# A change to a kernel

A Trainium2 kernel in raw Bass. Each change is traced through the code before it is run; then its result is given, and at the end why.

## The inputs

From the reference program:

~~~python
kernel_name = 'mk_xattn_seq_d1_seqx_r2_ba63a2'
_drawn_inputs = setup_inputs
def setup_inputs(seed: int=0):
    np.random.seed(seed)
    _w = jnp.asarray
    def _rec_inputs():
        import jax
        import jax.numpy as jnp
        _rk = jax.random.key(seed)
        x = -0.0003929 + 0.9999 * jax.random.normal(jax.random.fold_in(_rk, 1), (16, 512, 512), jnp.float32)
        _lenS = 512 - jax.random.randint(jax.random.fold_in(_rk, 7), (16,), 0, max(1, 512 // 4) + 1, jnp.int32)
        _lenS2 = 77 - jax.random.randint(jax.random.fold_in(_rk, 8), (16,), 0, max(1, 77 // 4) + 1, jnp.int32)
        _ctx_1024P = jax.random.normal(jax.random.fold_in(_rk, 11), (16, 16, 512), jnp.float32)
        _ctx_1024c = jax.random.dirichlet(jax.random.fold_in(_rk, 511), 0.3 * jnp.ones((16,), jnp.float32), (16, 77))
        _ctx_1024t = jnp.einsum('bsk,bkd->bsd', _ctx_1024c, _ctx_1024P)
        _ctx_1024t = _ctx_1024t * jax.lax.rsqrt(jnp.mean(jnp.square(_ctx_1024t)) + 1e-12) * 0.953939
        ctx_1024 = 2.81802e-05 + 1.00001 * (_ctx_1024t + 0.3 * jax.random.normal(jax.random.fold_in(_rk, 611), (16, 77, 512), jnp.float32))
        _validS = jnp.arange(512)[None, :] < _lenS[:, None]
        _validS2 = jnp.arange(77)[None, :] < _lenS2[:, None]
        _causal = jnp.tril(jnp.ones((512, 512), dtype=bool))
        mask_BxS_ff1 = jnp.where(jnp.ones((16, 512), dtype=bool), 1.0, 0.0).astype(jnp.float32)
        return (x, ctx_1024, mask_BxS_ff1)
    x, ctx_1024, mask_BxS_ff1 = _rec_inputs()
    def _L0_xattn_setup():
        import jax, jax.numpy as jnp
        import numpy as np
        B, L, D = (8, 1024, 512)
        key = jax.random.key(seed)
        ks = jax.random.split(key, 12)
        s = 1.0 / np.sqrt(D)
        return {'q': jax.random.normal(ks[0], (B, L, D), jnp.float32), 'k': jax.random.normal(ks[1], (B, L, D), jnp.float32), 'v': jax.random.normal(ks[2], (B, L, D), jnp.float32), 'mask': jnp.ones((B, L), jnp.float32), 'Wq': jax.random.normal(ks[3], (D, D), jnp.float32) * s, 'bq': jnp.zeros((D,), jnp.float32), 'Wk': jax.random.normal(ks[4], (D, D), jnp.float32) * s, 'bk': jnp.zeros((D,), jnp.float32), 'Wv': jax.random.normal(ks[5], (D, D), jnp.float32) * s, 'bv': jnp.zeros((D,), jnp.float32), 'Wg': jax.random.normal(ks[6], (2 * D, D), jnp.float32) * (1.0 / np.sqrt(2 * D)), 'bg': jnp.zeros((D,), jnp.float32)}
    _L0_xattn_all = _L0_xattn_setup()
    _L0_xattn_in = {k: v for k, v in _L0_xattn_all.items() if k in ('Wq', 'bq', 'Wk', 'bk', 'Wv', 'bv', 'Wg', 'bg')}
    del _L0_xattn_all
    return {'x': x, 'ctx_1024': ctx_1024, 'mask_BxS_ff1': mask_BxS_ff1, 'L0_xattn_Wq': _L0_xattn_in['Wq'], 'L0_xattn_bq': _L0_xattn_in['bq'], 'L0_xattn_Wk': _L0_xattn_in['Wk'], 'L0_xattn_bk': _L0_xattn_in['bk'], 'L0_xattn_Wv': _L0_xattn_in['Wv'], 'L0_xattn_bv': _L0_xattn_in['bv'], 'L0_xattn_Wg': _L0_xattn_in['Wg'], 'L0_xattn_bg': _L0_xattn_in['bg']}
def setup_inputs(seed=0):
    import zlib
    import numpy as np
    out = dict(_drawn_inputs(seed))
    spreads = {'L0_xattn_bq': (0.0, 0.551),
     'L0_xattn_bk': (0.0, 0.8),
     'L0_xattn_bv': (0.0, 0.1),
     'L0_xattn_bg': (0.0, 0.654)}
    factors = {}
    for name, (base, spread) in spreads.items():
        noise = np.random.default_rng([zlib.crc32(name.encode()), seed]).standard_normal(out[name].shape)
        drawn = base * np.exp(spread * noise) if base else spread * noise
        out[name] = jnp.asarray(drawn.astype(out[name].dtype))
    for name, factor in factors.items():
        out[name] = (out[name] * factor).astype(out[name].dtype)
    return out
~~~

## The kernel

This version passes the check below. Parts that the changes do not touch are left out, as marked.

~~~python
from contextlib import ExitStack
import concourse.bass as bass
import concourse.mybir as mybir
from concourse.alu_op_type import AluOpType as ALU
F32 = mybir.dt.float32
F32R = mybir.dt.float32r
ACT = mybir.ActivationFunctionType
AX = mybir.AxisListType
P = 128
B, L, D = 16, 512, 512
S = 77
SP = S + 1
C = D // P
T = L // P
HI, LO = 0, 1
SCALE = float(D) ** -0.5
GB = 8
G = B // GB
GK = GB * SP
HB = GB // 2
HK = HB * SP
KT = -(-GK // P)
KROWS = [min(P, GK - k * P) for k in range(KT)]
LO_A = 45
LO_B = S - LO_A
K_A, K_B = S + LO_A, S + LO_B
NBANK = 4
# ... lines 28 to 34 stand in the diff
H_FIRST = 4 * C
def group_jobs():
# ... lines 37 to 48 stand in the diff
JOBS = group_jobs()
J_GROUP = len(JOBS)
SPLIT_KINDS = ("ctxT", "vT")
H_GROUP = sum(j[0] in SPLIT_KINDS for j in JOBS)
HI_NUMBER = {j: sum(i[0] in SPLIT_KINDS for i in JOBS[:n]) for n, j in enumerate(JOBS)}
NUMBER = {j: n for n, j in enumerate(JOBS)}
J_ALL = J_FIRST + G * J_GROUP
PRODUCTS = [(HI, HI), (HI, LO), (LO, HI)]
def build(nc, x, ctx_in, mask, wq, bq, wk, bk, wv, bv, wg, bg, out):
    with ExitStack() as es:
        def sb(name, shape, dt=F32):
            return es.enter_context(nc.sbuf_tensor(name, shape, dt))
        def sem(name):
            return es.enter_context(nc.semaphore(name))
        bank = [es.enter_context(nc.psum_tensor(f"bank{i}", [P, 512], F32)) for i in range(8)]
        gate_ps, attn_ps, turn_ps = bank[0:2], bank[2:4], bank[4:6]
        score_ps, turn_a_ps = bank[6], bank[7]
        turn_b_ps = score_ps
        sT_ps = turn_a_ps
        v_dram = nc.dram_tensor("v_scratch", [B * SP, 2, 2 * D], F32, kind="Internal").ap()
        W_HL = 2 * C * D
        XT_WORDS = 2 * C * L
        SLOTS = 5
        arena_r = sb("arena_r", [P, 2 * C * GK + SLOTS * W_HL + 2 * D + 2 * 2 * D], F32R)
        at = [0]
        def take(words):
            at[0] += words
            return arena_r[:, at[0] - words:at[0]]
        def split_w(words):
            return words.rearrange("p (s c n) -> p s c n", s=2, c=C)
        ctxT_w = take(2 * C * GK)
        slot = [take(W_HL) for _ in range(SLOTS)]
        vT = take(2 * D).rearrange("p (s c k) -> p s c k", s=2, c=C)
        v_st = take(2 * 2 * D).rearrange("p (s n) -> p s n", s=2)
        ctxT = ctxT_w.rearrange("p (s c b k) -> p s c b k", s=2, c=C, b=GB)
        wkT, wqT, g_s, wg1_s, wg2_s = (split_w(w) for w in slot)
# ... lines 85 to 91 stand in the diff
        mt_b = [sb(f"mt_b{i}", [P, 2, C, SP], F32R) for i in range(2)]
        rows_w = sb("rows_w", [P, 2, C * D])
        stage = [rows_w[:, i, :].rearrange("p (c n) -> p c n", c=C) for i in range(2)]
        x_rows = [rows_w[:, i, :].rearrange("p (t n) -> p t n", t=T) for i in range(2)]
        work = sb("work", [P, GB * D])
        ctx_rows = work[:, :].rearrange("p (b n) -> p b n", b=GB)
        out_sb = work[:, 0:T * D].rearrange("p (t n) -> p t n", t=T)
# ... lines 99 to 106 stand in the diff
        v_f, vg_f, bv_bc, btot = (small[:, i * D:(i + 1) * D] for i in range(4))
        o = 0
        soft = []
        for n in (T * S, T * S, T * S, T * K_A, T * K_B):
            soft.append(small[:, o:o + n].rearrange("p (t k) -> p t k", t=T))
# ... lines 112 to 122 stand in the diff
        vec = sb("vec", [P, B * T + C])
# ... lines 124 to 139 stand in the diff
        x_turned, xT_hi, xT_made = sem("x_turned"), sem("xT_hi"), sem("xT_made")
        sT_done, sT_made, scores_done = sem("sT_done"), sem("sT_made"), sem("scores_done")
        max_made, shift_made, exp_made = sem("max_made"), sem("shift_made"), sem("exp_made")
        sum_made, rinv_made, prob_made = sem("sum_made"), sem("rinv_made"), sem("prob_made")
        prob_hi, prob_split = sem("prob_hi"), sem("prob_split")
        prob_stacked_a, prob_stacked_b = sem("prob_stacked_a"), sem("prob_stacked_b")
        wa_turned, wb_turned, wTa_made, wTb_made = sem("wa_turned"), sem("wb_turned"), sem("wTa_made"), sem("wTb_made")
        gate_done, attn_done = sem("gate_done"), sem("attn_done")
        tanh_made, prod_made, out_made = sem("tanh_made"), sem("prod_made"), sem("out_made")
        stored = [sem(f"stored{t}") for t in range(T)]
        x_v = x.rearrange("b (t p) d -> b t p d", p=P)
        out_v = out.rearrange("b (t p) d -> b t p d", p=P)
        def w_rows(w):
            return w.rearrange("(c p) n -> p c n", p=P)
        def f32(ap):
            return ap.bitcast(F32)
        def past(eng, sem_, value):
            if not isinstance(value, int) or value > 0:
                eng.wait_ge(sem_, value)
        block = es.enter_context(nc.Block())
        @block.sync
        def _(sync):
            sync.dma_start(stage[0], w_rows(wq)).then_inc(wq_in, 16)
            sync.dma_start(vec_rows[0:B * T, :], mask.rearrange("b (t p) -> (b t) p", p=P)).then_inc(vec_in, 16)
            sync.dma_start(vec_rows[B * T:B * T + C, :], bq.rearrange("(c p) -> c p", p=P)).then_inc(vec_in, 16)
# ... lines 165 to 192 stand in the diff
                                       f32(v_st[0:KROWS[k], :, cols:cols + D])).then_inc(done, 16)
            def load_vext(b, i):
                r = b * SP
# ... lines 196 to 203 stand in the diff
            def batch(b, i, more):
                for t in range(T):
                    sync.wait_ge(out_made, b * T + (t + 1))
                    sync.dma_start(out_v[b, t], out_sb[:, t, :]).then_inc(stored[t], 16)
                    if more:
                        sync.dma_start(x_rows[i][:, t, :], x_v[b + 2, t]).then_inc(x_in[i][t], 16)
                if more:
                    sync.wait_ge(attn_done, b * T + T)
                    load_vext(b + 2, i)
            for i in range(2):
                batch(i, i, True)
            with sync.Fori(1, B // 2 - 1) as j:
                for i in range(2):
                    batch(2 * j + i, i, True)
            for i in range(2):
                batch(B - 2 + i, i, False)
            for t in range(T):
                sync.wait_ge(stored[t], 16 * B)
        @block.tensor
        def _(pe):
            def products(ps, lhs, rhs, sem_, inc=1):
                n, last = 0, None
                for c in range(C):
                    for s, m in PRODUCTS:
                        last = pe.matmul(ps, lhs(s, c), rhs(m, c), start=(n == 0), stop=(n == 3 * C - 1))
                        n += 1
                if sem_ is not None:
                    last.then_inc(sem_, inc)
            pe.wait_ge(ident_made, 1)
            pe.wait_ge(vec_in, 32)
            NV = B * T + C
            pe.transpose(bank[J_VEC][:, 0:NV], vec_rows[:, :], ident[0:NV, 0:NV]).then_inc(job_done, 1)
            for landed, raw, first in ((wq_in, stage[0], J_WQT), (wk_in, stage[1], J_WKT)):
                pe.wait_ge(landed, 16)
                for ec in range(C):
                    j = first + ec
                    if j >= NBANK:
                        pe.wait_ge(job_drained, j - NBANK + 1)
# ... lines 242 to 254 stand in the diff
                j = J_WQG + dc
                pe.wait_ge(job_drained, j - NBANK + 1)
                products(bank[j % NBANK][:, :], lambda s, c: wqT[:, s, c, dc * P:(dc + 1) * P],
                         lambda s, c: wg1_s[:, s, c, :], job_done)
            with pe.Fori(0, G) as g:
                base = g * J_GROUP + J_FIRST
                pe.wait_ge(ctx_in_s, g * 16 + 16)
# ... lines 262 to 277 stand in the diff
                    n = KROWS[k] if kind in ("v", "vT", "vg") else P
                    if kind == "ctxT":
                        for i in range(HB):
                            last = pe.transpose(ps[:, i * SP:i * SP + S], ctx_rows[0:S, h * HB + i, k * P:(k + 1) * P], ident[0:S, 0:S])
                        last.then_inc(job_done, 1)
# ... lines 283 to 290 stand in the diff
                        last.then_inc(job_done, 1)
                    elif kind == "v":
                        products(ps[0:n, :], lambda s, c: ctx_keys[:, s, c, k * P:k * P + n], lambda s, c: wv_s[:, s, c, :], job_done)
                    elif kind == "vg":
                        products(ps[0:n, :], lambda s, c: vT[:, s, c, 0:n], lambda s, c: wg2_s[:, s, c, :], job_done)
            def turn_x(i, t):
                for c in range(C):
                    last = pe.transpose(turn_ps[t % 2][:, c * P:(c + 1) * P], x_rows[i][:, t, c * P:(c + 1) * P], ident[:, :])
                last.then_inc(x_turned, 1)
            def scores_T(b, i):
                pe.wait_ge(xT_made, b * T + T)
                pe.wait_ge(mt_split, b + 1)
                products(sT_ps[0:S, :], lambda s, c: mt_b[i][:, s, c, 0:S], lambda s, c: xT[i][:, s, c, :], sT_done)
            def turn_scores(b):
                pe.wait_ge(sT_made, b + 1)
                for t in range(T):
                    last = pe.transpose(score_ps[:, t * S:(t + 1) * S], sT[:, t * P:(t + 1) * P], ident[0:S, 0:S])
                last.then_inc(scores_done, 1)
            def gate_main(i, t, chunks):
                q = slice(t * P, (t + 1) * P)
                for c in chunks:
                    for s, m in PRODUCTS:
                        pe.matmul(gate_ps[t % 2][:, :], xT[i][:, s, c, q], wqg[:, m, c, :],
                                  start=(c == 0 and (s, m) == PRODUCTS[0]), stop=False)
            def turn_probs(b):
# ... lines 316 to 318 left out
                for t in range(T):
                    last = pe.transpose(turn_a_ps[0:K_A, t * P:(t + 1) * P], w_a[:, t, :], ident[:, :])
                last.then_inc(wa_turned, 1)
                for t in range(T):
                    last = pe.transpose(turn_b_ps[0:K_B, t * P:(t + 1) * P], w_b[:, t, :], ident[:, :])
                last.then_inc(wb_turned, 1)
            def attend(b, i, t):
                q = slice(t * P, (t + 1) * P)
                for ps, cols, done in ((gate_ps[t % 2], slice(D, 2 * D), gate_done), (attn_ps[t % 2], slice(0, D), attn_done)):
                    first = done is attn_done
                    pe.matmul(ps[:, :], wT[0:K_A, 0, q], v_ext[i][0:K_A, 0, cols], start=first, stop=False)
                    pe.matmul(ps[:, :], wT[0:K_B, 1, q], v_ext[i][0:K_B, 1, cols], start=False, stop=True).then_inc(done, 1)
            def batch(b, half, i, more):
# ... lines 332 to 343 left out
                def turn_next(t):
                    if more:
# ... lines 346 to 350 left out
                past(pe, prod_made, b * T)
# ... lines 352 to 356 left out
                pe.wait_ge(prod_made, b * T + 1)
                attend(b, i, 2)
                if more:
# ... lines 360 to 362 left out
                if more:
                    turn_scores(b + 1)
                pe.wait_ge(prod_made, b * T + 2)
                attend(b, i, 3)
                if more:
                    pe.wait_ge(tanh_made, b * T + 3)
                    pe.wait_ge(prod_made, b * T + 3)
            for t in range(T):
                pe.wait_ge(x_in[0][t], 16)
                if t >= 2:
                    pe.wait_ge(xT_made, t - 1)
                turn_x(0, t)
                if t == 2:
                    pe.wait_ge(job_drained, J_ALL)
                    gate_main(0, 0, range(C))
            scores_T(0, 0)
            gate_main(0, 1, range(C))
            turn_scores(0)
            for i in range(2):
                batch(i, 0, i, True)
            with pe.Fori(1, B // 2 - 1) as j:
                for i in range(2):
                    batch(2 * j + i, j, i, True)
            for i in range(2):
                batch(B - 2 + i, B // 2 - 1, i, i == 0)
        @block.scalar
        def _(act):
# ... lines 390 to 411 stand in the diff
                for j, (kind, k, h) in enumerate(JOBS):
                    if kind == "ctxT":
                        ps = bank[j % NBANK][:, 0:HK].rearrange("p (b k) -> p b k", b=HB)
                        hi_of(ps[:, :, 0:S], ctxT[:, HI, k, h * HB:(h + 1) * HB, 0:S], base + (j + 1))
                    elif kind == "vT":
                        n = KROWS[k]
# ... lines 418 to 431 stand in the diff
                               ACT.Copy).then_inc(xT_hi, 1)
            def stack_probs(b):
                act.wait_ge(prob_hi, b + 1)
                act.activation(w_a[:, :, S:K_A], w_a[:, :, 0:LO_A], ACT.Copy).then_inc(prob_stacked_a, 1)
                act.activation(w_b[:, :, S:K_B], w_a[:, :, LO_A:S], ACT.Copy).then_inc(prob_stacked_b, 1)
            def exps(b):
                act.wait_ge(shift_made, b + 1)
                act.activation(expd, shifted, ACT.Exp, scale=SCALE).then_inc(exp_made, 1)
            def tanh_tile(b, t):
                act.wait_ge(gate_done, b * T + (t + 1))
                act.activation(tanh_sb[:, t % 2, :], gate_ps[t % 2][:, :], ACT.Tanh, scale=0.5).then_inc(tanh_made, 1)
            def batch(b, i, more):
                act.wait_ge(wa_turned, b + 1)
                act.activation(wT[0:K_A, 0, :], turn_a_ps[0:K_A, :], ACT.Copy).then_inc(wTa_made, 1)
                act.wait_ge(wb_turned, b + 1)
                act.activation(wT[0:K_B, 1, :], turn_b_ps[0:K_B, :], ACT.Copy).then_inc(wTb_made, 1)
                tanh_tile(b, 0)
                if more:
                    xT_hi_tile(b + 1, 1 - i, 0)
                    xT_hi_tile(b + 1, 1 - i, 1)
                past(act, prod_made, b * T)
                tanh_tile(b, 1)
                if more:
                    xT_hi_tile(b + 1, 1 - i, 2)
# ... lines 456 to 466 stand in the diff
                xT_hi_tile(0, 0, t)
            exps(0)
            stack_probs(0)
            for i in range(2):
                batch(i, i, True)
            with act.Fori(1, B // 2 - 1) as j:
                for i in range(2):
                    batch(2 * j + i, i, True)
            for i in range(2):
                batch(B - 2 + i, i, i == 0)
        @block.vector
        def _(dve):
            dve.memset(ones[:, :], 1.0).then_inc(ones_made, 1)
            dve.memset(f32(ctxT[:, :, :, :, S:SP].rearrange("p s c b k -> p (s c b) k")), 0.0).then_inc(pads_made, 1)
# ... lines 481 to 495 stand in the diff
                last.then_inc(hi_sem, 1)
                dve.wait_ge(hi_sem, 1)
                for c in range(C):
                    last = dve.scalar_tensor_tensor(dst[:, LO, c, :], ones[:, :], col[:, c:c + 1], f32(dst[:, HI, c, :]),
                                                    ALU.mult, ALU.subtract)
                last.then_inc(made, 1)
            dve.wait_ge(job_done, J_VEC + 1)
# ... lines 503 to 537 stand in the diff
                def stage_lo(kind, k):
                    src, hi, lo, cols = (v_f, v_hi, v_lo, 0) if kind == "v" else (vg_f, vg_hi, vg_lo, D)
                    n = KROWS[k]
                    dve.wait_ge(hi, g * KT + (k + 1))
                    dve.tensor_tensor(v_st[0:n, LO, cols:cols + D], src[0:n, :], f32(v_st[0:n, HI, cols:cols + D]),
                                      ALU.subtract).then_inc(lo, 1)
                for j, (kind, k, h) in enumerate(JOBS):
# ... lines 545 to 550 stand in the diff
                        n = KROWS[k]
# ... lines 552 to 569 stand in the diff
                        if k:
                            dve.wait_ge(read, g * KT + k)
                        dve.wait_ge(job_done, base + (j + 1))
                        dve.tensor_tensor(dst[0:n, :], ps[0:n, :], bias[0:n, :], ALU.add).then_inc(job_drained, 1)
                        if kind == "vg":
                            if k + 1 < KT:
                                stage_lo("v", k + 1)
# ... lines 577 to 582 stand in the diff
                dve.wait_ge(mt_split_hi, b + 1)
                dve.tensor_tensor(mt_b[i][:, LO], mt[:, b], f32(mt_b[i][:, HI]), ALU.subtract).then_inc(mt_split, 1)
            def xT_lo_tile(b, i, t):
                dve.wait_ge(xT_hi, b * T + (t + 1))
                q = slice(t * P, (t + 1) * P)
                dve.tensor_tensor(xT[i][:, LO, :, q], turn_ps[t % 2][:, :].rearrange("p (c q) -> p c q", c=C),
                                  f32(xT[i][:, HI, :, q]), ALU.subtract).then_inc(xT_made, 1)
            def add_sb(b):
                dve.wait_ge(sT_done, b + 1)
                dve.tensor_scalar(sT, sT_ps[0:S, :], sb_c[0:S, bass.ds(b, 1)], None, ALU.add).then_inc(sT_made, 1)
            def softmax(b):
                sc = score_ps[:, 0:T * S].rearrange("p (t k) -> p t k", t=T)
                dve.wait_ge(scores_done, b + 1)
                dve.tensor_reduce(rowmax, sc, AX.X, ALU.max).then_inc(max_made, 1)
                dve.wait_ge(max_made, b + 1)
                dve.tensor_tensor(shifted, sc, rowmax.unsqueeze(2).broadcast_to([P, T, S]), ALU.subtract).then_inc(shift_made, 1)
                dve.wait_ge(exp_made, b + 1)
                dve.tensor_reduce(rowsum, expd, AX.X, ALU.add).then_inc(sum_made, 1)
                dve.wait_ge(sum_made, b + 1)
                dve.reciprocal(rinv, rowsum).then_inc(rinv_made, 1)
                dve.wait_ge(rinv_made, b + 1)
                dve.tensor_tensor(prob, expd, rinv.unsqueeze(2).broadcast_to([P, T, S]), ALU.mult).then_inc(prob_made, 1)
                dve.wait_ge(prob_made, b + 1)
# ... lines 606 to 644 stand in the diff
                batch(i, i, True, True)
            with dve.Fori(1, B // 2 - 1) as j:
                for i in range(2):
                    batch(2 * j + i, i, True, True)
            for i in range(2):
                batch(B - 2 + i, i, i == 0, False)
        @block.gpsimd
        def _(pool):
            pool.memset(ident[:, :], 0.0).then_inc(ident_zeroed, 1)
            pool.wait_ge(ident_zeroed, 1)
            pool.affine_select(out=ident[:, :], in_=ident[:, :], compare_op=ALU.not_equal, fill=1.0, base=0,
                               pattern=[[-1, P]], channel_multiplier=1).then_inc(ident_made, 1)
            def mt_hi(b, i):
                pool.tensor_copy(mt_b[i][:, HI], mt[:, b]).then_inc(mt_split_hi, 1)
            pool.wait_ge(job_drained, J_ALL)
            mt_hi(0, 0)
            mt_hi(1, 1)
            with pool.Fori(0, B // 2 - 1) as j:
                for i in range(2):
                    pool.wait_ge(sT_done, 2 * j + (i + 1))
                    pool.nop()
                    mt_hi(2 * j + (i + 2), i)
_ARGS = ["x", "ctx_1024", "mask_BxS_ff1", "L0_xattn_Wq", "L0_xattn_bq", "L0_xattn_Wk", "L0_xattn_bk",
         "L0_xattn_Wv", "L0_xattn_bv", "L0_xattn_Wg", "L0_xattn_bg"]
def kernel(**inputs):
# ... lines 670 to 674 left out
    for name in _ARGS:
        a = np.ascontiguousarray(inputs[name])
        arrays[f"in_{name}"] = a
        args.append(nc.dram_tensor(f"in_{name}", a.shape, mybir.dt.from_np(a.dtype), kind="ExternalInput").ap())
    out = nc.dram_tensor("out_y", (B, L, D), F32, kind="ExternalOutput").ap()
# ... lines 680 to 682 left out
~~~

## The check

Each version is built for the chip and then run in the instruction-level simulator with its race detector on. The run must end, and the outputs must be finite and agree with the reference within bounds. A version can fail by a data race, a semaphore race, a deadlock, NaN or inf, wrong values, a read of memory that it has not written, or a refusal by the build. The simulator fills memory that was never written with NaN and refuses most reads of bytes that still belong to an earlier tile.

## Change 1, to the kernel above

~~~diff
--- before.py
+++ after.py
@@ -28,7 +28,8 @@
 J_VEC = 0
 J_WQT = J_VEC + 1
 J_WKT = J_WQT + C
-J_G = J_WKT + C
+J_U = J_WKT + C
+J_G = J_U + 1
 J_BTOT = J_G + C
 J_WQG = J_BTOT + 1
 J_FIRST = J_WQG + C
@@ -37,12 +38,16 @@
     jobs = [("ctxT", c, 0) for c in range(C)]
     for c in range(C):
         jobs += [("mt", c, 0), ("ctxT", c, 1)]
-    jobs += [("sb", 0, 0)] + [("mt", c, 1) for c in range(C)] + [("sb", 0, 1)]
+    rest = [("mt", c, 1) for c in range(C)]
     for k in range(KT + 1):
         if k >= 1:
             jobs.append(("vT", k - 1, 0))
+        if k == KT:
+            jobs += rest
         if k < KT:
             jobs.append(("v", k, 0))
+        if k == 0:
+            jobs += [rest.pop(0), rest.pop(0)]
         if k >= 1:
             jobs.append(("vg", k - 1, 0))
     return jobs
@@ -85,7 +90,6 @@
         wv_s = wkT
         wqg = sb("wqg", [P, 2, C, D], F32R)
         bq_bc = sb("bq_bc", [P, 2, C, P], F32R)
-        u_bc = sb("u_bc", [P, 2, C, P], F32R)
         xT = [slot[i][:, 0:XT_WORDS].rearrange("p (s c q) -> p s c q", s=2, c=C) for i in (0, 1)]
         v_ext = [ctxT_w[:, i * 4 * D:(i + 1) * 4 * D].rearrange("p (h n) -> p h n", h=2) for i in range(2)]
         wT = slot[3][:, 0:2 * L].rearrange("p (h q) -> p h q", h=2)
@@ -99,8 +103,7 @@
         tanh_sb = work[:, T * D:(T + 2) * D].rearrange("p (i n) -> p i n", i=2)
         prod_sb = work[:, (T + 2) * D:(T + 4) * D].rearrange("p (i n) -> p i n", i=2)
         mt = sb("mt", [P, B, C, SP])
-        sb_c = sb("sb_c", [SP, B])
-        sb_diag = sb("sb_diag", [SP, HB, SP])
+        sb_c = sb("sb_c", [S, B])
         sT_raw = sb("sT", [P, L])
         sT = sT_raw[0:S, :]
         small = sb("small", [P, 4 * D])
@@ -112,11 +115,12 @@
             o += n
         shifted, expd, prob, w_a, w_b = soft
         dot_tmp = sT_raw[:, :]
-        sb_sum = sb("sb_sum", [SP, HB])
+        sb_dot = sb("sb_dot", [S, GB])
         stat = sb("stat", [P, 3, T])
         rowmax, rowsum, rinv = stat[:, 0, :], stat[:, 1, :], stat[:, 2, :]
         bq_row, bk_row = v_f, vg_f
-        u_c, wqbk_c, bqbk = sb("u_c", [P, C]), sb("wqbk_c", [P, C]), sb("bqbk", [P, 1])
+        u_row = sb("u_row", [P, D])
+        wqbk_c, bqbk = sb("wqbk_c", [P, C]), sb("bqbk", [P, 1])
         ident = sb("ident", [P, P])
         ones = sb("ones", [P, P])
         vec_rows = sb("vec_rows", [B * T + C, P])
@@ -124,16 +128,16 @@
         bq_c = vec[:, B * T:B * T + C]
         half_mask = sb("half_mask", [P, B * T])
         wq_in, wg1_in, wk_in, wv_in, wg2_in = (sem(n) for n in ("wq_in", "wg1_in", "wk_in", "wv_in", "wg2_in"))
-        vec_in, brow_in, bias_in, ctx_in_s = sem("vec_in"), sem("brow_in"), sem("bias_in"), sem("ctx_in_s")
-        dots_made, u_hi, u_made, diag_made, sb_made = (sem(n) for n in ("dots_made", "u_hi", "u_made", "diag_made", "sb_made"))
+        vec_in, brow_in, ctx_in_s = sem("vec_in"), sem("brow_in"), sem("ctx_in_s")
+        dots_made, sb_made = sem("dots_made"), sem("sb_made")
         ones_made, ident_zeroed, ident_made = sem("ones_made"), sem("ident_zeroed"), sem("ident_made")
         vec_made, bq_hi, bq_made, pads_made = sem("vec_made"), sem("bq_hi"), sem("bq_made"), sem("pads_made")
         job_done = sem("job_done")
         hi_made = sem("hi_made")
         job_drained = sem("job_drained")
-        w_hi, w_split = sem("w_hi"), sem("w_split")
+        wg1_hi, wg1_split, w_hi, w_split = sem("wg1_hi"), sem("wg1_split"), sem("w_hi"), sem("w_split")
         v_hi, v_lo, vg_hi, vg_lo = sem("v_hi"), sem("v_lo"), sem("vg_hi"), sem("vg_lo")
-        v_stored, vg_stored = sem("v_stored"), sem("vg_stored")
+        v_free, vg_free = sem("v_free"), sem("vg_free")
         x_in = [[sem(f"x_in{i}{t}") for t in range(T)] for i in range(2)]
         vext_in = [sem(f"vext_in{i}") for i in range(2)]
         mt_split_hi, mt_split = sem("mt_split_hi"), sem("mt_split")
@@ -165,28 +169,28 @@
             sync.dma_start(stage[1], w_rows(wk)).then_inc(wk_in, 16)
             for row, b_ in ((bq_row, bq), (bk_row, bk)):
                 sync.dma_start(row, b_.rearrange("(a n) -> a n", a=1).broadcast_to([P, D])).then_inc(brow_in, 16)
-            for row, b_ in ((btot, bg), (bv_bc, bv)):
-                sync.dma_start(row, b_.rearrange("(a n) -> a n", a=1).broadcast_to([P, D])).then_inc(bias_in, 16)
+            for row, b_, landed in ((btot, bg, vg_free), (bv_bc, bv, v_free)):
+                sync.dma_start(row, b_.rearrange("(a n) -> a n", a=1).broadcast_to([P, D])).then_inc(landed, 16)
             sync.wait_ge(job_done, J_WQT + C)
             sync.wait_ge(dots_made, C)
             sync.dma_start(stage[0], w_rows(wg[0:D, :])).then_inc(wg1_in, 16)
             sync.dma_start(ctx_rows[0:S], ctx_in[0:GB].rearrange("b k d -> k b d")).then_inc(ctx_in_s, 16)
             sync.wait_ge(job_done, J_WKT + C)
-            sync.wait_ge(dots_made, 2 * C)
             sync.dma_start(stage[1], w_rows(wv)).then_inc(wv_in, 16)
-            sync.wait_ge(w_split, 1)
+            sync.wait_ge(wg1_split, C)
             sync.dma_start(stage[0], w_rows(wg[D:2 * D, :])).then_inc(wg2_in, 16)
-            sync.wait_ge(w_split, 3)
+            sync.wait_ge(w_split, 2 * C)
             for b in range(2):
                 for t in range(T):
                     sync.dma_start(x_rows[b][:, t, :], x_v[b, t]).then_inc(x_in[b][t], 16)
             for g in range(G):
                 if g + 1 < G:
                     sync.wait_ge(job_done, J_FIRST + g * J_GROUP + NUMBER["ctxT", C - 1, 1] + 1)
+                    sync.wait_ge(dots_made, C + 1 + (g + 1) * GB)
                     sync.dma_start(ctx_rows[0:S], ctx_in[(g + 1) * GB:(g + 2) * GB].rearrange("b k d -> k b d")).then_inc(ctx_in_s, 16)
                 for kind, k, _ in JOBS:
                     if kind in ("v", "vg"):
-                        made, done, cols = (v_lo, v_stored, 0) if kind == "v" else (vg_lo, vg_stored, D)
+                        made, done, cols = (v_lo, v_free, 0) if kind == "v" else (vg_lo, vg_free, D)
                         r0 = g * GK + k * P
                         sync.wait_ge(made, g * KT + k + 1)
                         sync.dma_start(v_dram[r0:r0 + KROWS[k], :, cols:cols + D],
@@ -196,8 +200,8 @@
                 for h, lo0, n in ((0, 0, LO_A), (1, LO_A, LO_B)):
                     sync.dma_start(f32(v_ext[i][0:S, h, :]), v_dram[bass.ds(r, S), HI, :]).then_inc(vext_in[i], 16)
                     sync.dma_start(f32(v_ext[i][S:S + n, h, :]), v_dram[bass.ds(r + lo0, n), LO, :]).then_inc(vext_in[i], 16)
-            sync.wait_ge(v_stored, 16 * G * KT)
-            sync.wait_ge(vg_stored, 16 * G * KT)
+            sync.wait_ge(v_free, 16 * (G * KT + 1))
+            sync.wait_ge(vg_free, 16 * (G * KT + 1))
             sync.wait_ge(job_done, J_ALL)
             for b in range(2):
                 load_vext(b, b)
@@ -242,13 +246,15 @@
                     for rc in range(C):
                         last = pe.transpose(bank[j % NBANK][:, rc * P:(rc + 1) * P], raw[:, rc, ec * P:(ec + 1) * P], ident[:, :])
                     last.then_inc(job_done, 1)
+            pe.wait_ge(bq_made, 1)
+            pe.wait_ge(job_drained, J_WKT + C)
+            products(bank[J_U % NBANK][:, :], lambda s, c: bq_bc[:, s, c, :], lambda s, c: wkT[:, s, c, :], job_done)
             for cc in range(C):
                 j = J_G + cc
-                pe.wait_ge(job_drained, J_WKT + C)
+                pe.wait_ge(job_drained, max(J_WKT + C, j - NBANK + 1))
                 products(bank[j % NBANK][:, :], lambda s, c: wkT[:, s, c, cc * P:(cc + 1) * P],
                          lambda s, c: wqT[:, s, c, :], job_done)
-            pe.wait_ge(w_split, 1)
-            pe.wait_ge(bq_made, 1)
+            pe.wait_ge(wg1_split, C)
             pe.wait_ge(job_drained, J_BTOT - NBANK + 1)
             products(bank[J_BTOT % NBANK][:, :], lambda s, c: bq_bc[:, s, c, :], lambda s, c: wg1_s[:, s, c, :], job_done)
             for dc in range(C):
@@ -262,16 +268,14 @@
                 ctx_keys = ctxT_w.rearrange("p (s c k) -> p s c k", s=2, c=C)
                 for j, (kind, k, h) in enumerate(JOBS):
                     free = max(j - NBANK + 1, 0)
-                    if kind in ("mt", "sb"):
+                    if kind == "mt":
                         free = max(free, NUMBER["ctxT", C - 1, h] + 1)
                     if kind == "vT":
                         free = max(free, NUMBER["v", k, 0] + 1)
                     if kind == "vg":
                         free = max(free, NUMBER["vT", k, 0] + 1)
-                    if kind == "sb" and h == 0:
-                        pe.wait_ge(u_made, 1)
                     if kind == "v" and k == 0:
-                        pe.wait_ge(w_split, 3)
+                        pe.wait_ge(w_split, 2 * C)
                     pe.wait_ge(job_drained, base + free)
                     ps = bank[j % NBANK]
                     hs = slice(h * HB, (h + 1) * HB)
@@ -283,8 +287,6 @@
                     elif kind == "mt":
                         products(ps[:, 0:HK], lambda s, c: g_s[:, s, c, k * P:(k + 1) * P],
                                  lambda s, c: ctxT[:, s, c, hs, :], job_done)
-                    elif kind == "sb":
-                        products(ps[:, 0:HK], lambda s, c: u_bc[:, s, c, :], lambda s, c: ctxT[:, s, c, hs, :], job_done)
                     elif kind == "vT":
                         for c in range(C):
                             last = pe.transpose(ps[:, c * P:c * P + n], v_f[0:n, c * P:(c + 1) * P], ident[0:n, 0:n])
@@ -390,22 +392,23 @@
             def hi_of(ps, dst, job):
                 act.wait_ge(job_done, job)
                 act.activation(dst, ps, ACT.Copy).then_inc(hi_made, 1)
-            def split_hi(dst, raw, landed):
-                act.wait_ge(landed, 16)
-                act.activation(dst[:, HI], raw, ACT.Copy).then_inc(w_hi, 1)
-            for first, dst in ((J_WQT, wqT), (J_WKT, wkT), (J_G, g_s)):
+            def split_hi(dst, raw, c, signal):
+                act.activation(dst[:, HI, c, :], raw[:, c, :], ACT.Copy).then_inc(signal, 1)
+            for first, dst in ((J_WQT, wqT), (J_WKT, wkT)):
                 for c in range(C):
-                    j = first + c
-                    hi_of(bank[j % NBANK][:, :], dst[:, HI, c, :], j + 1)
-                    if j == J_G + 1:
-                        split_hi(wg1_s, stage[0], wg1_in)
-            for dc in range(C):
-                j = J_WQG + dc
-                hi_of(bank[j % NBANK][:, :], wqg[:, HI, dc, :], j + 1)
-                if dc == 0:
-                    split_hi(wv_s, stage[1], wv_in)
-                if dc == 2:
-                    split_hi(wg2_s, stage[0], wg2_in)
+                    hi_of(bank[(first + c) % NBANK][:, :], dst[:, HI, c, :], first + c + 1)
+            act.wait_ge(wg1_in, 16)
+            for c in range(C):
+                j = J_G + c
+                split_hi(wg1_s, stage[0], c, wg1_hi)
+                hi_of(bank[j % NBANK][:, :], g_s[:, HI, c, :], j + 1)
+            act.wait_ge(wv_in, 16)
+            act.wait_ge(wg2_in, 16)
+            for c in range(C):
+                j = J_WQG + c
+                hi_of(bank[j % NBANK][:, :], wqg[:, HI, c, :], j + 1)
+                split_hi(wv_s, stage[1], c, w_hi)
+                split_hi(wg2_s, stage[0], c, w_hi)
             act.wait_ge(pads_made, 1)
             with act.Fori(0, G) as g:
                 base = g * J_GROUP + J_FIRST
@@ -418,14 +421,11 @@
                         ps = bank[j % NBANK][:, :].rearrange("p (c k) -> p c k", c=C)
                         hi_of(ps[:, :, 0:n], vT[:, HI, :, 0:n], base + (j + 1))
                     elif kind in ("v", "vg"):
-                        src, done, staged, cols = (v_f, v_hi, v_stored, 0) if kind == "v" else (vg_f, vg_hi, vg_stored, D)
+                        src, done, free, cols = (v_f, v_hi, v_free, 0) if kind == "v" else (vg_f, vg_hi, vg_free, D)
                         n = KROWS[k]
                         act.wait_ge(job_drained, base + (j + 1))
-                        if k:
-                            act.wait_ge(staged, g * (16 * KT) + 16 * k)
+                        act.wait_ge(free, g * (16 * KT) + 16 * (k + 1))
                         act.activation(v_st[0:n, HI, cols:cols + D], src[0:n, :], ACT.Copy).then_inc(done, 1)
-                act.wait_ge(v_stored, g * (16 * KT) + 16 * KT)
-                act.wait_ge(vg_stored, g * (16 * KT) + 16 * KT)
             def xT_hi_tile(b, i, t):
                 act.wait_ge(x_turned, b * T + (t + 1))
                 act.activation(xT[i][:, HI, :, t * P:(t + 1) * P], turn_ps[t % 2][:, :].rearrange("p (c q) -> p c q", c=C),
@@ -456,11 +456,11 @@
                     xT_hi_tile(b + 1, 1 - i, 3)
                 act.wait_ge(prod_made, b * T + 1)
                 tanh_tile(b, 2)
+                act.wait_ge(prod_made, b * T + 2)
+                tanh_tile(b, 3)
                 if more:
                     exps(b + 1)
                     stack_probs(b + 1)
-                act.wait_ge(prod_made, b * T + 2)
-                tanh_tile(b, 3)
                 if more:
                     act.wait_ge(prod_made, b * T + 3)
             for t in range(T):
@@ -481,15 +481,13 @@
             def lo_of(ps, dst_hi, dst_lo, n):
                 dve.wait_ge(hi_made, n)
                 dve.tensor_tensor(dst_lo, ps, f32(dst_hi), ALU.subtract).then_inc(job_drained, 1)
-            def split_lo(dst, raw, n):
-                dve.wait_ge(w_hi, n)
-                dve.tensor_tensor(dst[:, LO], raw, f32(dst[:, HI]), ALU.subtract).then_inc(w_split, 1)
-            def dots(raw, row, dst, n):
-                for c in range(C):
-                    if n + c:
-                        dve.wait_ge(dots_made, n + c)
-                    dve.tensor_tensor_reduce(dot_tmp, raw[:, c, :], row, 1.0, 0.0, ALU.mult, ALU.add,
-                                             dst[:, c:c + 1]).then_inc(dots_made, 1)
+            def split_lo(dst, raw, c, hi_sem, n, signal):
+                dve.wait_ge(hi_sem, n)
+                dve.tensor_tensor(dst[:, LO, c, :], raw[:, c, :], f32(dst[:, HI, c, :]), ALU.subtract).then_inc(signal, 1)
+            def dot(raw, row, col, n):
+                if n:
+                    dve.wait_ge(dots_made, n)
+                dve.tensor_tensor_reduce(dot_tmp, raw, row, 1.0, 0.0, ALU.mult, ALU.add, col).then_inc(dots_made, 1)
             def broadcast(dst, col, hi_sem, made):
                 for c in range(C):
                     last = dve.tensor_scalar(dst[:, HI, c, :], ones[:, :], col[:, c:c + 1], None, ALU.mult)
@@ -503,35 +501,31 @@
             dve.tensor_copy(vec[:, :], bank[J_VEC][:, 0:B * T + C]).then_inc(vec_made, 1)
             dve.wait_ge(vec_made, 1)
             dve.tensor_scalar(half_mask[:, :], vec[:, 0:B * T], 0.5, None, ALU.mult).then_inc(job_drained, 1)
+            dve.wait_ge(ones_made, 1)
+            broadcast(bq_bc, bq_c, bq_hi, bq_made)
             for ec in range(C):
                 lo_of(bank[(J_WQT + ec) % NBANK][:, :], wqT[:, HI, ec, :], wqT[:, LO, ec, :], ec + 1)
+            for ec in range(C):
+                lo_of(bank[(J_WKT + ec) % NBANK][:, :], wkT[:, HI, ec, :], wkT[:, LO, ec, :], C + ec + 1)
             dve.wait_ge(brow_in, 32)
             dve.wait_ge(wq_in, 16)
-            dots(stage[0], bk_row, wqbk_c, 0)
-            for ec in range(C):
-                lo_of(bank[(J_WKT + ec) % NBANK][:, :], wkT[:, HI, ec, :], wkT[:, LO, ec, :], C + ec + 1)
-            dve.wait_ge(wk_in, 16)
-            dots(stage[1], bq_row, u_c, C)
-            dve.wait_ge(dots_made, 2 * C)
-            dve.tensor_tensor_reduce(dot_tmp, bq_row, bk_row, 1.0, 0.0, ALU.mult, ALU.add, bqbk[:, 0:1]).then_inc(dots_made, 1)
-            dve.wait_ge(ones_made, 1)
-            broadcast(bq_bc, bq_c, bq_hi, bq_made)
-            for cc in range(C):
-                lo_of(bank[(J_G + cc) % NBANK][:, :], g_s[:, HI, cc, :], g_s[:, LO, cc, :], 2 * C + cc + 1)
-                if cc == 1:
-                    split_lo(wg1_s, stage[0], 1)
-            dve.wait_ge(dots_made, 2 * C)
-            broadcast(u_bc, u_c, u_hi, u_made)
-            dve.wait_ge(bias_in, 32)
+            for c in range(C):
+                dot(stage[0][:, c, :], bk_row, wqbk_c[:, c:c + 1], c)
+            dot(bq_row, bk_row, bqbk[:, 0:1], C)
+            dve.wait_ge(job_done, J_U + 1)
+            dve.tensor_copy(u_row[:, :], bank[J_U % NBANK][:, :]).then_inc(job_drained, 1)
+            for c in range(C):
+                split_lo(wg1_s, stage[0], c, wg1_hi, c + 1, wg1_split)
+                lo_of(bank[(J_G + c) % NBANK][:, :], g_s[:, HI, c, :], g_s[:, LO, c, :], 2 * C + c + 1)
+            dve.wait_ge(vg_free, 16)
             dve.wait_ge(job_done, J_BTOT + 1)
             dve.tensor_tensor(btot, bank[J_BTOT % NBANK][:, :], btot, ALU.add).then_inc(job_drained, 1)
-            for dc in range(C):
-                lo_of(bank[(J_WQG + dc) % NBANK][:, :], wqg[:, HI, dc, :], wqg[:, LO, dc, :], 3 * C + dc + 1)
-                if dc == 0:
-                    split_lo(wv_s, stage[1], 2)
-                if dc == 2:
-                    split_lo(wg2_s, stage[0], 3)
-            dve.wait_ge(dots_made, 2 * C + 1)
+            for c in range(C):
+                lo_of(bank[(J_WQG + c) % NBANK][:, :], wqg[:, HI, c, :], wqg[:, LO, c, :], 3 * C + c + 1)
+                split_lo(wv_s, stage[1], c, w_hi, 2 * c + 1, w_split)
+                split_lo(wg2_s, stage[0], c, w_hi, 2 * c + 2, w_split)
+            dve.wait_ge(v_free, 16)
+            dve.wait_ge(dots_made, C + 1)
             with dve.Fori(0, G) as g:
                 base = g * J_GROUP + J_FIRST
                 hbase = g * H_GROUP + H_FIRST
@@ -545,6 +539,8 @@
                     ps = bank[j % NBANK]
                     ps_b = ps[:, 0:HK].rearrange("p (b k) -> p b k", b=HB)
                     if kind == "ctxT":
+                        if (k, h) == (0, 0):
+                            dve.wait_ge(ctx_in_s, g * 16 + 16)
                         bs = slice(h * HB, (h + 1) * HB)
                         lo_of(ps_b[:, :, 0:S], ctxT[:, HI, k, bs, 0:S], ctxT[:, LO, k, bs, 0:S], hbase + (HI_NUMBER[kind, k, h] + 1))
                     elif kind == "vT":
@@ -552,18 +548,14 @@
                         ps_c = ps[:, :].rearrange("p (c k) -> p c k", c=C)
                         lo_of(ps_c[:, :, 0:n], vT[:, HI, :, 0:n], vT[:, LO, :, 0:n], hbase + (HI_NUMBER[kind, k, h] + 1))
                     elif kind == "mt":
+                        if h == 0:
+                            for i in (2 * k, 2 * k + 1):
+                                dve.wait_ge(dots_made, g * GB + (C + 1 + i))
+                                dve.tensor_tensor_reduce(dot_tmp[0:S], ctx_rows[0:S, i, :], u_row[0:S, :], 1.0, 0.0,
+                                                         ALU.mult, ALU.add, sb_dot[:, i:i + 1]).then_inc(dots_made, 1)
                         dve.wait_ge(job_done, base + (j + 1))
                         dve.tensor_scalar(mt[:, bass.ds(g * GB + h * HB, HB), k, :], ps_b, wqbk_c[:, k:k + 1], None,
                                           ALU.add).then_inc(job_drained, 1)
-                    elif kind == "sb":
-                        dve.wait_ge(job_done, base + (j + 1))
-                        dve.tensor_tensor(sb_diag[:, :, :], ps_b[0:SP], ident[0:SP, 0:SP].unsqueeze(1).broadcast_to([SP, HB, SP]),
-                                          ALU.mult).then_inc(job_drained, 1)
-                        dve.wait_ge(job_drained, base + (j + 1))
-                        dve.tensor_reduce(sb_sum[:, :], sb_diag[:, :, :], AX.X, ALU.add).then_inc(diag_made, 1)
-                        dve.wait_ge(diag_made, g * 2 + (h + 1))
-                        dve.tensor_scalar(sb_c[:, bass.ds(g * GB + h * HB, HB)], sb_sum[:, :], bqbk[0:SP, 0:1], None,
-                                          ALU.add).then_inc(sb_made, 1)
                     else:
                         n = KROWS[k]
                         dst, bias, read = (v_f, bv_bc, v_lo) if kind == "v" else (vg_f, btot, vg_lo)
@@ -577,6 +569,9 @@
                             stage_lo("vg", k)
                         elif k == 0:
                             stage_lo("v", 0)
+                dve.wait_ge(dots_made, g * GB + (C + 1 + GB))
+                dve.tensor_scalar(sb_c[:, bass.ds(g * GB, GB)], sb_dot[:, :], bqbk[0:S, 0:1], None, ALU.add).then_inc(sb_made, 1)
+                dve.wait_ge(sb_made, g + 1)
                 dve.wait_ge(v_lo, g * KT + KT)
                 dve.wait_ge(vg_lo, g * KT + KT)
             def mt_lo(b, i):
@@ -606,39 +601,45 @@
                 dve.tensor_copy(w_a[:, :, 0:S].bitcast(F32R), prob).then_inc(prob_hi, 1)
                 dve.wait_ge(prob_hi, b + 1)
                 dve.tensor_tensor(w_b[:, :, 0:S].bitcast(F32R), prob, w_a[:, :, 0:S], ALU.subtract).then_inc(prob_split, 1)
-            def finish(b, t):
+            def product(b, t):
                 dve.wait_ge(tanh_made, b * T + (t + 1))
                 dve.wait_ge(attn_done, b * T + (t + 1))
+                if t >= 2:
+                    dve.wait_ge(out_made, b * T + (t - 1))
+                else:
+                    past(dve, out_made, b * T + (t - 1))
                 dve.scalar_tensor_tensor(prod_sb[:, t % 2, :], tanh_sb[:, t % 2, :], 1.0, attn_ps[t % 2][:, :],
                                          ALU.add, ALU.mult).then_inc(prod_made, 1)
+            def output(b, i, t):
                 dve.wait_ge(prod_made, b * T + (t + 1))
                 past(dve, stored[t], b * 16)
-                hm = half_mask[:, bass.ds(b * T + t, 1)]
-                dve.scalar_tensor_tensor(out_sb[:, t, :], prod_sb[:, t % 2, :], hm, x_rows_of[0][:, t, :],
-                                         ALU.mult, ALU.add).then_inc(out_made, 1)
-            x_rows_of = [None]
+                dve.scalar_tensor_tensor(out_sb[:, t, :], prod_sb[:, t % 2, :], half_mask[:, bass.ds(b * T + t, 1)],
+                                         x_rows[i][:, t, :], ALU.mult, ALU.add).then_inc(out_made, 1)
             def batch(b, i, more, more2):
-                x_rows_of[0] = x_rows[i]
-                finish(b, 0)
-                if more:
-                    xT_lo_tile(b + 1, 1 - i, 0)
-                    xT_lo_tile(b + 1, 1 - i, 1)
-                finish(b, 1)
-                if more:
-                    xT_lo_tile(b + 1, 1 - i, 2)
-                    xT_lo_tile(b + 1, 1 - i, 3)
+                n = 1 - i
+                product(b, 0)
+                if more:
+                    xT_lo_tile(b + 1, n, 0)
+                    xT_lo_tile(b + 1, n, 1)
+                output(b, i, 0)
+                product(b, 1)
+                if more:
+                    xT_lo_tile(b + 1, n, 2)
+                    xT_lo_tile(b + 1, n, 3)
+                output(b, i, 1)
                 if more2:
                     mt_lo(b + 2, i)
-                finish(b, 2)
+                product(b, 2)
+                output(b, i, 2)
                 if more:
                     add_sb(b + 1)
                     softmax(b + 1)
-                finish(b, 3)
+                product(b, 3)
+                output(b, i, 3)
             for t in range(T):
                 xT_lo_tile(0, 0, t)
             mt_lo(0, 0)
             mt_lo(1, 1)
-            dve.wait_ge(sb_made, 2 * G)
             add_sb(0)
             softmax(0)
             for i in range(2):
~~~

### Trace

1. The diff, in order.
   - J_U is added at job 9, and J_G moves to 10.
   - JOBS loses "sb", and its h=1 "mt" jobs move among the v jobs.
   - u_bc, sb_diag, sb_sum and u_c go; u_row and sb_dot come; sb_c shrinks to [S, B].
   - bias_in and the stored semaphores merge into v_free and vg_free. wg1_hi and wg1_split are new, and w_hi/w_split now count chunks.
   - sync: thresholds change, and a dots_made wait comes before each later ctx load.
   - PE: J_U product, new G waits, no sb jobs.
   - ScalarE: chunked weight splits, waits on `free`, and tanh tile 3 before exps.
   - VectorE: U copy, dots on ctx_rows, sb_c once per group, and finish split into product and output.

2. Numbers. P=128, C=4, GK=624, KT=5, last KROWS 112. J_WQT=1, J_WKT=5, J_U=9, J_G=10, J_BTOT=14, J_WQG=15, J_FIRST=19. A group is ctxT 8 + mt 8 + v 5 + vT 5 + vg 5 = 31 jobs. The order is ctxT/mt in 0..11, v0=12, mt=13,14, vT0=15, v1=16, vg0=17, and so on to vT4=27, mt=28,29, vg4=30. `rest.pop(0)` runs twice at k=0, which leaves two for k=KT.

3. Are the banks free in setup? Job 9 uses bank 1 and waits job_drained 9, so jobs 0..8 are drained. G jobs 10, 11, 12 take banks 2, 3, 0 under the same wait. Job 13 takes bank 1 with `max(J_WKT + C, j - NBANK + 1)` = 10, which is U's copy. BTOT at 14 waits 11. VectorE drains in exactly that order: vec, wqT, wkT, u_row, G, btot, wqg. No bank is taken early.

4. Is u right? wkT[e, ec, d] = wk[d, e], so `bq_bc` times `wkT` gives sum_e bq[e] wk[d,e] in every row. The dot of a ctx row with u_row plus bqbk is the old sb term. bq_bc is made before PE's `pe.wait_ge(bq_made, 1)`. The values agree.

5. u_row is written by VectorE and read by VectorE in the group loop with no direct wait; the Trainium skill's VectorE page warns that the pipeline drain does not make such a read safe. Job 13 on PE waits job_drained 10, ScalarE's hi of job 13 follows, and VectorE's lo_of for it waits hi_made 12. That chain orders the write first. btot passes likewise: job 18 waits drained 15.

6. Weight buffers. wv_s is wkT. ScalarE writes its chunk 0 after job_done 16, beyond U, G and BTOT on PE, whose matmuls complete in program order by the skill's TensorE page. stage[0] gets wg1 after dots_made 4 and the wq transposes, then wg2 after wg1_split 4, each following the ScalarE read through wg1_hi. stage[1] gets wv after job_done 9; its removed dots no longer read it. x_rows waits w_split 8, two per chunk. VectorE's waits 2c+1 and 2c+2 match ScalarE's wv, wg2 order.

7. Could setup stall? wg1 needs dots 4, which need wkT hi, issued by ScalarE before `act.wait_ge(wg1_in, 16)`. wg2 needs wg1_split 4, needing G hi's, issued before the wg2_in wait. PE's BTOT waits wg1_split and job_drained 11, neither of which needs wg2. No cycle.

8. v_free carries a bias load and stores. Can a wait be met by the wrong one? VectorE waits 16 before the loop, so store 0, behind v_lo 1, comes after the bias landed. ScalarE at k waits g*80+16(k+1): g=0 gives 16, 32 ... 80; g=1, k=0 gives 96 = bias plus five stores. Each next store needs v_lo, needs v_hi, needs the prior store. One DMA at a time; final 176 matches. vg_free has the same chain, with its bias wait before btot. The removed end-of-group waits are thus replaced for HI; LO follows v_hi.

9. v0 now stands before any h=1 mt, with free only max(9, 0), while ctxT jobs 9 and 11 may be undrained. Does it read unfinished keys? It reads flat columns 0..127, batches 0 and 1; half 0 spans 0..311 and its last ctxT is job 3. Job 13 waits 12, so v1 and later see half 1 as well. Closed by the columns.

10. Staging order. VectorE v1 waits v_lo 1, done at v0; at vg0 it waits v_hi 2 and vg_hi 1, both ahead of vT1 on ScalarE. sync stores in JOBS order v0, v1, vg0. The ctx load it performs first in g=0 needs 12 jobs and dots, no store. vT4 (27) precedes vg4 with free 28. HI_NUMBER is computed from the new JOBS and H_FIRST=16 still matches 4+4+4+4. No stall.

11. dots_made: setup 0..4 gives 5. Group g, dot i waits 5+8g+i; i runs 0,1 at mt(0,0) through 6,7 at mt(3,0). sb_c waits 13+8g. sync's reload waits 13, so ctx_rows is not overwritten while read. VectorE's own ctx_in_s wait sits at job (0,0). dot_tmp's rewrites are serial. sb_made g+1 protects sb_dot and sb_c; the dropped 2*G wait is covered. Later tanh writes to work follow through probs and gate_done.

12. Space: new names are u_row at 2048 bytes and sb_dot at 32 bytes; u_bc alone freed 4096 and sb_diag 1248. Use falls. The reduce's operands are SBUF and start at partition 0.

13. ScalarE tanh tile 3 before exps(b+1): does a cycle form? Tile 3 needs gate_done 4b+4 from attend 3, which needs turn_scores, needing sT_made from VectorE's add_sb, placed before softmax waits on exp_made. Attend 3 itself needs products 0 and 1 only. So add_sb, turn_scores, attend 3, tanh 3, exps proceed. tanh_sb[1] is protected by prod_made 4b+2. Part of PE's batch is left out, but the printed lines give this chain.

14. product/output. product t waits out_made 4b+t-1: b=0,t=0 is -1, skipped; b=0,t=2 is 1; b=1,t=0 is 3, after output(0,2); b=15,t=3 is 62, after output(15,1). In the Fori, t=0 forms `b * T + (t - 1)`, a register expression plus -1, at least 7 when j=1. Nothing printed forbids it. output waits prod_made; sync's store and x reload follow out_made. Output 0 now follows xT_lo 0 and 1 of the next batch, whose x was loaded from output(b-1), so it does not wait on itself.

15. Weighing: no fault stands. The riskiest new access is v0 reading ctx_keys before half 1 is finished, closed by its columns 0..127 with ctxT job 3 drained; next is VectorE's u_row, closed by job 13's wait on job_drained 10. A small doubt remains on the negative constant and the left-out PE lines. The forecast is a pass.

Verdict before the run: it passes the check (chance of passing: 86 in 100).

### Result

The version passed the check.

## Why change 1 passed

A near version deadlocked:

~~~text
DeadlockException: Deadlock detected!
simulate(): machine quiescent with 34 timeline(s) still parked — deadlock:
  core 0 I-1820: parked on SemWait { wait: SyncWait { sync_type: semaphore, id: 130, ant_name: Some("v_free"), wait_mode: sem_ge_reg, wait_value: None, wait_reg: Some("Activation_tmp_1817") }, receive_overhead_ns: 8 }
  core 0 I-2346: parked on SemWait { wait: SyncWait { sync_type: semaphore, id: 126, ant_name: Some("v_hi"), wait_mode: sem_ge_reg, wait_value: None, wait_reg: Some("DVE_tmp_2343") }, receive_overhead_ns: 7 }
[cut]
~~~

From that version to this one:

~~~diff
--- before.py
+++ after.py
@@ -129,6 +129,6 @@
         half_mask = sb("half_mask", [P, B * T])
         wq_in, wg1_in, wk_in, wv_in, wg2_in = (sem(n) for n in ("wq_in", "wg1_in", "wk_in", "wv_in", "wg2_in"))
-        vec_in, brow_in, bias_in, ctx_in_s = sem("vec_in"), sem("brow_in"), sem("bias_in"), sem("ctx_in_s")
-        dots_made, u_made, sb_made = sem("dots_made"), sem("u_made"), sem("sb_made")
+        vec_in, brow_in, ctx_in_s = sem("vec_in"), sem("brow_in"), sem("ctx_in_s")
+        dots_made, sb_made = sem("dots_made"), sem("sb_made")
         ones_made, ident_zeroed, ident_made = sem("ones_made"), sem("ident_zeroed"), sem("ident_made")
         vec_made, bq_hi, bq_made, pads_made = sem("vec_made"), sem("bq_hi"), sem("bq_made"), sem("pads_made")
@@ -187,5 +187,5 @@
                 if g + 1 < G:
                     sync.wait_ge(job_done, J_FIRST + g * J_GROUP + NUMBER["ctxT", C - 1, 1] + 1)
-                    sync.wait_ge(sb_made, g + 1)
+                    sync.wait_ge(dots_made, C + 1 + (g + 1) * GB)
                     sync.dma_start(ctx_rows[0:S], ctx_in[(g + 1) * GB:(g + 2) * GB].rearrange("b k d -> k b d")).then_inc(ctx_in_s, 16)
                 for kind, k, _ in JOBS:
@@ -549,5 +549,5 @@
                         lo_of(ps_c[:, :, 0:n], vT[:, HI, :, 0:n], vT[:, LO, :, 0:n], hbase + (HI_NUMBER[kind, k, h] + 1))
                     elif kind == "mt":
-                        if h == 1:
+                        if h == 0:
                             for i in (2 * k, 2 * k + 1):
                                 dve.wait_ge(dots_made, g * GB + (C + 1 + i))
~~~

It holds where sync's reload of `ctx_rows` stands ahead of the v stores on the same queue. In group 0 sync waits `dots_made, C + 1 + (g + 1) * GB`, which is 13. Setup gives 5 increments, and the eight dots run under `if h == 0:` at mt jobs 4, 6, 8 and 10, before v0 at job 12. No store is needed to reach 13.

The near version waited `sb_made, g + 1`. That increment follows all JOBS, so it needs every v job, while sync had not issued store 0. ScalarE passes v0 on the bias's 16, then parks at v1 on `v_free` 32. VectorE at vg0 calls `stage_lo("v", k + 1)` and parks on `v_hi` 2. The message prints an Activation wait on `v_free` and a DVE wait on `v_hi`; the values sit in registers, so 32 and 2 are likely, not printed.

The second hunk alone would probably not suffice (not run): under `if h == 1:` dots 4 to 7 would sit at jobs 28 and 29, behind v1 to v4, so 13 would still wait for a store. The rule, from the code, is that a wait on sync's queue must not need a later DMA of that queue.

On a chip. No chip run of this version is shown, and a pass in the simulator leaves that open.

The trace in hindsight. Step 10 decided it: "The ctx load it performs first in g=0 needs 12 jobs and dots, no store". Step 11 supplies the rest, with dots 6 and 7 at mt(3,0), job 10, ahead of v0 at job 12. The counts 13, 96 and 176 recount correctly. Step 15 ranked the v0 read of `ctx_keys` as riskiest and did not name the reload wait, although step 10 had closed it. Step 13 left part of PE's batch open as left out, and step 14 left open the register expression with -1; the run settles both for the simulator.

To carry over. When a DMA queue gains a wait ahead of its own stores, find the job that gives the last needed increment and check that no earlier instruction on that engine waits, through other engines, for one of those stores.
